# A change to a kernel

A Trainium2 kernel in Tile. Each change is traced through the code before it is run; then its result is given, and at the end why.

## The reference

~~~python
import numpy as np
import jax
import jax.numpy as jnp
def _softmax(x, axis=-1):
    return jax.nn.softmax(x, axis=axis)
def _gelu(x):
    return jax.nn.gelu(x, approximate=True)
def _silu(x):
    return jax.nn.silu(x)
def _sigmoid(x):
    return jax.nn.sigmoid(x)
def _layernorm(x, axis=-1, eps=1e-05):
    m = jnp.mean(x, axis=axis, keepdims=True)
    v = jnp.var(x, axis=axis, keepdims=True)
    return (x - m) / jnp.sqrt(v + eps)
def _scatter_add(tgt, idx, src, axis=0):
    return tgt.at[idx].add(src)
def _segment_sum(src, seg, n):
    return jax.ops.segment_sum(src, seg, n)
kernel_name = 'mk_prb_d1_jaxref_r4_309c20'
def setup_inputs(seed: int=0):
    np.random.seed(seed)
    _w = jnp.asarray
    def _L0_attn_setup():
        import jax, jax.numpy as jnp
        import numpy as np
        B, T, C = (8, 256, 512)
        def wkv(time_decay, time_first, k, v):
            w = -jnp.exp(time_decay)
            u = time_first
            b, t, c = k.shape
            k_t = jnp.transpose(k, (1, 0, 2))
            v_t = jnp.transpose(v, (1, 0, 2))
            def step(carry, kv):
                p, q, o = carry
                kt, vt = kv
                no = jnp.maximum(o, u + kt)
                A = jnp.exp(o - no)
                Bc = jnp.exp(u + kt - no)
                y = (A * p + Bc * vt) / (A * q + Bc)
                no2 = jnp.maximum(w + o, kt)
                A2 = jnp.exp(w + o - no2)
                B2 = jnp.exp(kt - no2)
                return ((A2 * p + B2 * vt, A2 * q + B2, no2), y)
            init = (jnp.zeros((b, c), k.dtype), jnp.zeros((b, c), k.dtype), jnp.full((b, c), -1e+38, k.dtype))
            _, y = jax.lax.scan(step, init, (k_t, v_t))
            return jnp.transpose(y, (1, 0, 2))
        key = jax.random.key(seed)
        k1, k2, k3, k4, k5 = jax.random.split(key, 5)
        x = jax.random.normal(k1, (B, T, C), dtype=jnp.float32)
        W_rvk = jax.random.normal(k2, (3 * C, C), dtype=jnp.float32) / np.sqrt(C).astype(np.float32)
        W_out = jax.random.normal(k3, (C, C), dtype=jnp.float32) / np.sqrt(C).astype(np.float32)
        time_decay = jax.random.normal(k4, (C,), dtype=jnp.float32) * 0.1
        time_first = jax.random.normal(k5, (C,), dtype=jnp.float32) * 0.1
        return {'x': x, 'W_rvk': W_rvk, 'W_out': W_out, 'time_decay': time_decay, 'time_first': time_first}
    _L0_attn_in = _L0_attn_setup()
    def _L0_ffn_setup():
        import jax, jax.numpy as jnp
        import numpy as np
        B, S, H = (2, 512, 512)
        INTER = 256
        N_ROUTED = 8
        ZERO = 4
        TOTAL = N_ROUTED + ZERO
        TOP_K = 2
        SCALE = 1.5
        key = jax.random.key(seed)
        k0, k1, k2, k3, k4, k5 = jax.random.split(key, 6)
        w = 0.02
        return {'hidden_states': jax.random.normal(k0, (B, S, H), jnp.float32), 'classifier_w': jax.random.normal(k1, (TOTAL, H), jnp.float32) * w, 'e_score_correction_bias': jax.random.normal(k2, (TOTAL,), jnp.float32) * w, 'gate_w': jax.random.normal(k3, (N_ROUTED, INTER, H), jnp.float32) * w, 'up_w': jax.random.normal(k4, (N_ROUTED, INTER, H), jnp.float32) * w, 'down_w': jax.random.normal(k5, (N_ROUTED, H, INTER), jnp.float32) * w}
    _L0_ffn_in = _L0_ffn_setup()
    _d = {'L0_attn_x': _L0_attn_in['x'], 'L0_attn_W_rvk': _L0_attn_in['W_rvk'], 'L0_attn_W_out': _L0_attn_in['W_out'], 'L0_attn_time_decay': _L0_attn_in['time_decay'], 'L0_attn_time_first': _L0_attn_in['time_first'], 'L0_ffn_classifier_w': _L0_ffn_in['classifier_w'], 'L0_ffn_e_score_correction_bias': _L0_ffn_in['e_score_correction_bias'], 'L0_ffn_gate_w': _L0_ffn_in['gate_w'], 'L0_ffn_up_w': _L0_ffn_in['up_w'], 'L0_ffn_down_w': _L0_ffn_in['down_w']}
    _x0 = _d['L0_attn_x']
    _d['L0_attn_x'] = jax.random.normal(jax.random.fold_in(jax.random.key(seed), 1), (1, 2048, 512), dtype=_x0.dtype)
    del _x0
    return _d
def reference(L0_attn_x, L0_attn_W_rvk, L0_attn_W_out, L0_attn_time_decay, L0_attn_time_first, L0_ffn_classifier_w, L0_ffn_e_score_correction_bias, L0_ffn_gate_w, L0_ffn_up_w, L0_ffn_down_w):
    def _L0_attn_ref(x, W_rvk, W_out, time_decay, time_first):
        import jax, jax.numpy as jnp
        import numpy as np
        B, T, C = (8, 256, 512)
        def wkv(time_decay, time_first, k, v):
            w = -jnp.exp(time_decay)
            u = time_first
            b, t, c = k.shape
            k_t = jnp.transpose(k, (1, 0, 2))
            v_t = jnp.transpose(v, (1, 0, 2))
            def step(carry, kv):
                p, q, o = carry
                kt, vt = kv
                no = jnp.maximum(o, u + kt)
                A = jnp.exp(o - no)
                Bc = jnp.exp(u + kt - no)
                y = (A * p + Bc * vt) / (A * q + Bc)
                no2 = jnp.maximum(w + o, kt)
                A2 = jnp.exp(w + o - no2)
                B2 = jnp.exp(kt - no2)
                return ((A2 * p + B2 * vt, A2 * q + B2, no2), y)
            init = (jnp.zeros((b, c), k.dtype), jnp.zeros((b, c), k.dtype), jnp.full((b, c), -1e+38, k.dtype))
            _, y = jax.lax.scan(step, init, (k_t, v_t))
            return jnp.transpose(y, (1, 0, 2))
        rvk = jnp.einsum('btc,dc->btd', x, W_rvk)
        r, v, k = jnp.split(rvk, 3, axis=-1)
        y = jax.nn.sigmoid(r) * wkv(time_decay, time_first, k, v)
        return jnp.einsum('btc,dc->btd', y, W_out)
    def _L0_ffn_ref(hidden_states, classifier_w, e_score_correction_bias, gate_w, up_w, down_w):
        import jax, jax.numpy as jnp
        import numpy as np
        B, S, H = (2, 512, 512)
        INTER = 256
        N_ROUTED = 8
        ZERO = 4
        TOTAL = N_ROUTED + ZERO
        TOP_K = 2
        SCALE = 1.5
        x = hidden_states
        total = classifier_w.shape[0]
        n_routed = gate_w.shape[0]
        logits = jnp.einsum('bsh,eh->bse', x, classifier_w)
        probs = jax.nn.softmax(logits, axis=-1)
        biased = probs + e_score_correction_bias
        _, idx = jax.lax.top_k(biased, TOP_K)
        rw = jnp.take_along_axis(probs, idx, axis=-1) * SCALE
        w_full = jnp.sum(jax.nn.one_hot(idx, total, dtype=x.dtype) * rw[..., None], axis=-2)
        g = jnp.einsum('bsh,eih->bsei', x, gate_w)
        u = jnp.einsum('bsh,eih->bsei', x, up_w)
        act = jax.nn.silu(g) * u
        expert_out = jnp.einsum('bsei,ehi->bseh', act, down_w)
        out = jnp.einsum('bse,bseh->bsh', w_full[..., :n_routed], expert_out)
        out = out + x * jnp.sum(w_full[..., n_routed:], axis=-1, keepdims=True)
        return out
    x = L0_attn_x
    xn = _layernorm(x, axis=-1)
    x = x + _L0_attn_ref(xn, L0_attn_W_rvk, L0_attn_W_out, L0_attn_time_decay, L0_attn_time_first) + _L0_ffn_ref(xn, L0_ffn_classifier_w, L0_ffn_e_score_correction_bias, L0_ffn_gate_w, L0_ffn_up_w, L0_ffn_down_w)
    return x
~~~

## The kernel

This version passes the check below. Parts that the changes do not touch are left out, as marked.

~~~python
from contextlib import ExitStack
import numpy as np
import concourse.bass as bass
import concourse.tile as tile
from concourse import mybir
from concourse._compat import with_exitstack
from concourse.masks import make_identity, make_upper_triangular
F32 = mybir.dt.float32
BF16 = mybir.dt.bfloat16
I32 = mybir.dt.int32
U16 = mybir.dt.uint16
AF = mybir.ActivationFunctionType
ALU = mybir.AluOpType
AX = mybir.AxisListType
SP = mybir.EngineType.SP
P = 128
T = 2048
C = 512
CC = C // P
TB = 512
NTB = T // TB
NJ = TB // P
NT = T // P
E = 8
ET = 12
INTER = 256
IC = INTER // P
# ... lines 28 to 31 left out
MIXED = 2
GROUP = 32
TILES = 23
MIXED_AT = (3, 7)
MAX_TILES = 40
FAR = 8192.0
NV = 5
HALF = TB // 2
QW = 32
@with_exitstack
def layer(ctx: ExitStack, tc: tile.TileContext, x, w_rvk, w_out, decay, first, cls, ebias, gu, down, out):
    nc = tc.nc
    def pool(name, bufs, **kw):
        return ctx.enter_context(tc.tile_pool(name=name, bufs=bufs, **kw))
    const = pool("const", 1)
    keep = pool("keep", 1)
    xyp = pool("xy", 5)
# ... lines 49 to 52 left out
    small = pool("small", 2)
    kvp = pool("kv", 5)
# ... lines 55 to 61 left out
    ps_mm, ps_gu, ps_tr = (
        early.enter_context(tc.tile_pool(name=name, bufs=2, **psum)) for name in ("ps_mm", "ps_gu", "ps_tr")
    )
    banks = {}
    def change_banks():
        early.close()
        for name, n in (("gu", 1), ("p2", 1), ("p1", 2), ("p3", 1), ("pr", 1)):
            banks[name] = pool(f"ps_{name}", n, **psum)
    def bank(name, label, shape=(TB,)):
        return banks[name].tile([P, *shape], F32, tag=name, name=label)
    routing = ExitStack()
    rp = routing.enter_context(tc.tile_pool(name="route", bufs=1))
    xs = dram.tile([T, C], F32, tag="xs", name="xs")
    xt = {}
    def load_x(b):
        if b < 3:
            t = ewp.tile([P, NJ, C], F32, tag="gw", name=f"x{b}")
        else:
            t = xyp.tile([P, NJ, C], F32, tag="xy", name=f"x{b}")
        for j in range(NJ):
            i = b * NJ + j
            nc.sync.dma_start(t[:, j, :], x[i * P : (i + 1) * P, :])
            xt[i] = t[:, j, :]
    wrvk_sb = {}
    def load_w(n):
        wrvk_sb[n] = keep.tile([P, CC, C], F32, tag=f"wrvk{n}", name=f"wrvk{n}")
        nc.sync.dma_start(wrvk_sb[n], w_rvk[n])
    load_x(0)
    load_w(2)
    cls_sb = const.tile([P, CC, QW], F32, tag="cls", name="cls_sb")
# ... lines 92 to 97 left out
    bias_sb = const.tile([P, ET], F32, tag="bias", name="bias_sb")
    nc.sync.dma_start(bias_sb, ebias.partition_broadcast(P))
    wdec = const.tile([P, CC], F32, tag="wdec", name="wdec")
    nc.sync.dma_start(wdec, decay)
    first_sb = const.tile([P, CC], F32, tag="first", name="first_sb")
# ... lines 103 to 105 left out
    def store_xn(b):
        for j in range(NJ):
            i = b * NJ + j
            nc.sync.dma_start(xs[i * P : (i + 1) * P, :], xt[i])
    ones = const.tile([P, P], BF16, tag="ones", name="ones")
# ... lines 111 to 113 left out
    def begin_output():
        nc.gpsimd.tensor_copy(spare[:, 1:2], mx[:, 0:1])
        for b in range(NTB):
            bs = slice(b * TB, (b + 1) * TB)
            nc.gpsimd.dma_start(out[bs, :], x[bs, :])
        nc.gpsimd.dma_start(out[T:, :], blank)
    ident = const.tile([P, P], F32, tag="ident", name="ident")
    make_identity(nc, ident)
    eps_sb = const.tile([P, 2], F32, tag="eps", name="eps_sb")
    nc.gpsimd.memset(eps_sb[:, 0:1], EPS)
    halves = const.tile([P, 2, ET], F32, tag="halves", name="halves")
    by_half = ident.rearrange("p (t c e) -> p t c e", t=2, c=2)
    nc.gpsimd.tensor_add(halves, by_half[:, :, 0, :ET], by_half[:, :, 1, :ET])
    before = const.tile([P, P], BF16, tag="before", name="before")
    make_upper_triangular(nc, before, 1.0, diag=False)
    rank = const.tile([P, ET], F32, tag="rank", name="rank")
    for n in range(ET):
        nc.gpsimd.memset(rank[:, n : n + 1], float(ET - n))
    def iota(shape, pattern, cm, tag, dt, base=0):
        i32 = rp.tile([P, *shape], I32, tag=f"{tag}_i", name=f"{tag}_i")
        nc.gpsimd.iota(i32, pattern=pattern, base=base, channel_multiplier=cm)
        t = const.tile([P, *shape], dt, tag=tag, name=tag)
# ... lines 136 to 138 left out
    tiles128 = iota([MAX_TILES, 2], [[P, MAX_TILES], [0, 2]], 0, "tiles128", BF16)
    tiles_f = iota([MAX_TILES], [[P, MAX_TILES]], 0, "tiles_f", F32)
    number = iota([MIXED], [[1, MIXED]], 0, "number", F32, 1)
    expert = iota([E], [[1, E]], 0, "expert", F32)
    tok_j = iota([2, NT // 2, 2], [[0, 2], [2, NT // 2], [1, 2]], 0, "tok_j", BF16, 1)
    tok_p = iota([1], [[0, 1]], 1, "tok_p", F32)
    spare = iota([2], [[0, 2]], 1, "spare", F32, T + P)
    vals = rp.tile([P, 2, NT // 2, NV, 2], BF16, tag="vals", name="vals")
    nc.gpsimd.tensor_copy(vals[:, :, :, 0, :], tok_j)
    nc.gpsimd.tensor_copy(
        vals[:, :, :, 1, :], tok_p.unsqueeze(1).unsqueeze(2).to_broadcast([P, 2, NT // 2, 2])
    )
    one8 = rp.tile([P, E], F32, tag="one8", name="one8")
    nc.gpsimd.memset(one8, 1.0)
    hotb = rp.tile([P, NT + 1, E], BF16, tag="hotb", name="hotb")
    nc.gpsimd.memset(hotb[:, NT, :], 0.0)
    state = []
    for c in range(CC):
        s = const.tile([P, 5], F32, tag=f"state{c}", name=f"state{c}")
        nc.gpsimd.memset(s, 0.0)
        nc.gpsimd.memset(s[:, 0:1], O_INIT)
        state.append(s)
    nc.scalar.activation(eps_sb[:, 1:2], eps_sb[:, 0:1], AF.Sqrt)
    mv = const.tile([P, NT, 2], F32, tag="mv", name="mv")
    rstd = const.tile([P, NT], F32, tag="rstd", name="rstd")
# ... lines 164 to 207 stand in the diff
        for k in range(2):
            for q in range(4):
                t, h = q // 2, q % 2
                nc.tensor.matmul(
                    lg[q * QW : (q + 1) * QW, :],
                    cls_sb[:, 2 * h + k, :],
                    xnT[b][:, 2 * h + k, t * HALF : (t + 1) * HALF],
                    start=(k == 0),
                    stop=(k == 1),
                    tile_position=(0, q * QW),
                )
        lgs[b] = rows.tile([P, HALF], F32, tag="rb", name=f"lgs{b}")
        nc.scalar.copy(lgs[b], lg)
    def add_halves(b):
        block = pl[:, b * NJ : (b + 1) * NJ, :].rearrange("p (t j) e -> p t j e", t=2)
# ... lines 223 to 226 left out
    yT, kvr = {}, {}
    def project(b, c, parts=(("k", 2), ("v", 1), ("r", 0))):
        n = f"{b}_{c}"
        for name, m in parts:
            ps = ps_mm.tile([P, TB], F32, tag="mm", name=f"p{name}{n}")
            for k in range(CC):
                nc.tensor.matmul(
                    ps,
                    wrvk_sb[m][:, k, c * P : (c + 1) * P],
                    xnT[b][:, k, :],
# ... lines 237 to 241 left out
            t = (erp if name == "r" else kvp).tile([P, TB], F32, tag=name, name=f"{name}{n}")
            if name == "r":
                nc.scalar.activation(t, ps, AF.Exp, scale=-1.0)
            else:
                nc.scalar.copy(t, ps)
            kvr[b, c, name] = t
            yield
    def scan(b, c):
        n = f"{b}_{c}"
        s = state[c]
        w, cf = wdec[:, c : c + 1], cfac[:, c : c + 1]
        k = kvr[b, c, "k"]
        if c == 0:
            yT[b] = xyp.tile([P, CC, TB], F32, tag="xy", name=f"yT{b}")
        obv = wk1.tile([P, 3, TB + 1], F32, tag="obv", name=f"obv{n}")
        nc.vector.tensor_copy(obv[:, :, 0:1], s[:, 0:3].unsqueeze(2))
        o, bs, bvs = (obv[:, m, 0:TB] for m in range(3))
        o2, b2, bv = (obv[:, m, 1 : TB + 1] for m in range(3))
        nc.vector.tensor_tensor_scan(o2, w.to_broadcast([P, TB]), k, s[:, 0:1], ALU.add, ALU.max)
        a2 = wk1.tile([P, TB], F32, tag="a2", name=f"a2{n}")
        nc.vector.scalar_tensor_tensor(a2, o, w, o2, ALU.add, ALU.subtract)
        nc.vector.tensor_sub(b2, k, o2)
        yield
        nc.scalar.activation(a2, a2, AF.Exp)
        nc.scalar.activation(b2, b2, AF.Exp)
        yield
        v = kvr[b, c, "v"]
        sums = wk1.tile([P, 2, TB], F32, tag="sums", name=f"sums{n}")
        sq, sp = sums[:, 0, :], sums[:, 1, :]
        nc.vector.tensor_tensor_scan(sq, bs, a2, s[:, 3:4], ALU.add, ALU.mult)
        nc.vector.tensor_mul(bv, b2, v)
        nc.vector.tensor_tensor_scan(sp, bvs, a2, s[:, 4:5], ALU.add, ALU.mult)
        er = kvr[b, c, "r"]
        if b > 0:
            nc.scalar.activation(er, er, AF.Exp, scale=-1.0)
        den, num = sq, a2
        if b + 1 < NTB:
            nc.vector.tensor_copy(s[:, 0:3].unsqueeze(2), obv[:, :, TB : TB + 1])
            nc.vector.tensor_copy(s[:, 3:5].unsqueeze(2), sums[:, :, TB - 1 : TB])
        nc.vector.scalar_tensor_tensor(den, b2, cf, sq, ALU.mult, ALU.add)
        nc.vector.scalar_tensor_tensor(den, er, 1.0, den, ALU.add, ALU.mult)
        nc.vector.scalar_tensor_tensor(num, bv, cf, sp, ALU.mult, ALU.add)
        yield
        for hs in (slice(0, HALF), slice(HALF, TB)):
            nc.vector.reciprocal(den[:, hs], den[:, hs])
            if hs.start == 0:
                yield
        nc.vector.tensor_mul(yT[b][:, c, :], num, den)
        yield
    wsum = {}
    left, owed = {}, []
    def weights(m, k):
        return wrvk_sb[m][:, 2 * k : 2 * k + 2, :]
# ... lines 295 to 304 left out
    def r_weights(k, n):
        both = wrvk_sb[0][:, 2 * k : 2 * k + 2, :].rearrange("p k (q w n) -> p k q w n", q=2, w=2)
        return both[:, :, :, 1 - n, :]
    def sum_r_weights(first):
        if first:
            for n in (2, 3, 4):
                rsum[n] = sump.tile([P, 2, 2, P], F32, tag=f"R{n}", name=f"R{n}")
            rsum[1] = r_weights(0, 1)
            nc.vector.tensor_sub(rsum[3], r_weights(1, 1), r_weights(0, 1))
            nc.vector.tensor_sub(rsum[1], r_weights(0, 1), r_weights(0, 0))
        else:
            nc.vector.tensor_add(rsum[2], rsum[3], r_weights(0, 0))
            nc.vector.tensor_sub(rsum[4], r_weights(1, 0), rsum[2])
# ... lines 318 to 354 left out
    def seven(b, c):
# ... lines 356 to 359 left out
        def place(pool_, name):
            kvr[b, c, name] = pool_.tile([P, TB], F32, tag=name, name=f"{name}{n}")
            return kvr[b, c, name]
        def multiply(ps, m, begin, end):
            a, w = factors(b, m)
            for k in range(2):
                nc.tensor.matmul(
# ... lines 367 to 371 left out
                    skip_group_check=True,
                )
        def add(dst, src):
# ... lines 375 to 420 left out
        nc.scalar.copy(k[:, HALF:], p1[:, :HALF])
        yield
        multiply(p3, 3, False, True)
        nc.scalar.copy(more[:, :HALF], p3[:, :HALF])
        owe(lambda: add(v, more))
        next_sums((4,))
        yield
    def sevens(b, c, with_r):
        n = f"{b}_{c}"
        t, ps = {}, {}
        def place(pool_, name, c_, role):
            t[role] = kvr[b, c_, name] = pool_.tile([P, TB], F32, tag=name, name=f"{name}{b}_{c_}")
            return t[role]
        def at(m):
            which = {2: "p2", 3: "p3", 5: "p3"}.get(m, "p1")
            if with_r and which != "p2":
# ... lines 437 to 440 left out
                return ps["pr"][:, h * HALF : (h + 1) * HALF]
            if m in (1, 2, 5):
                ps[which] = bank(which, f"{which}{'r' if with_r else ''}_{n}")
            return ps[which][:, :HALF]
        def multiply(m):
            dst = at(m)
# ... lines 447 to 453 left out
            for k in range(2):
                nc.tensor.matmul(
# ... lines 456 to 460 left out
                    skip_group_check=True,
# ... lines 462 to 467 left out
        pool_, k_at, v_at = (erp, ("r", c + 1), ("r", c)) if with_r else (kvp, ("k", c), ("v", c))
        def m1():
            src = multiply(1)
            nc.scalar.copy(place(pool_, *k_at, "k")[:, :HALF], src)
        def m6():
            src = multiply(6)
            nc.scalar.copy(place(pool_, *v_at, "v")[:, :HALF], src)
        def m5():
            src = multiply(5)
            t["more"] = five.tile([P, TB], F32, tag="more", name=f"more{'r' if with_r else ''}{n}")
            nc.scalar.copy(t["more"][:, HALF:], src)
        def m2():
            src = multiply(2)
            owe(lambda: nc.vector.tensor_add(t["k"][:, :HALF], t["k"][:, :HALF], src))
        def m7():
            src = multiply(7)
            nc.scalar.copy(t["v"][:, HALF:], src)
        def m4():
            src = multiply(4)
            nc.scalar.copy(t["k"][:, HALF:], src)
        def m3():
            src = multiply(3)
            nc.scalar.copy(t["more"][:, :HALF], src)
            owe(lambda: nc.vector.tensor_add(t["v"], t["v"], t["more"]))
        return {1: m1, 2: m2, 3: m3, 4: m4, 5: m5, 6: m6, 7: m7}, next_sums
    def pair(b, c):
        A, _ = sevens(b, c, False)
        B, next_sums = sevens(b, c + 1, False)
        R, _ = sevens(b, c, True)
        order = "A1 A5 R1 A6 A2 R5 A7 A3 R6 A4 B1 R2 B5 B6 R7 B3 B7 R3 B2 B4 R4".split()
        done = set()
        for name in order:
            while owed and owed[0][0] <= clock[0]:
                owed.pop(0)[1]()
            {"A": A, "B": B, "R": R}[name[0]][int(name[1])]()
            done.add(name)
# ... lines 504 to 508 left out
    clock = [0]
    def owe(work):
        owed.append((clock[0] + 2, work))
    def emit_owed(force=False):
        while owed and (force or not head):
            owed.pop(0)[1]()
    head = True
    units = [(b, c) for b in range(NTB) for c in range(CC)]
    LEAD = 2
    def whole(gen):
# ... lines 519 to 525 stand in the diff
            yield from seven(*units[u])
        change_banks()
        for b in range(1, NTB):
            for c in range(0, CC, 2):
                yield from pair(b, c)
        emit_owed()
    products = all_products()
# ... lines 533 to 541 stand in the diff
    for _ in range(26):
# ... lines 543 to 550 stand in the diff
        else:
# ... lines 552 to 560 stand in the diff
    def wide(tag, n=1):
        shape = [P, NT, ET] if n == 1 else [P, n, NT, ET]
        return rp.tile(shape, F32, tag=tag, name=tag)
    def narrow(tag):
        return rp.tile([P, NT], F32, tag=tag, name=tag)
    def per_expert(a):
        return a.unsqueeze(2).to_broadcast([P, NT, ET])
    def per_tile(a, n=ET):
        return a.unsqueeze(1).to_broadcast([P, NT, n])
    mx = narrow("mx")
    nc.vector.tensor_reduce(mx, pl, AX.X, ALU.max)
    probs = wide("probs")
    nc.vector.tensor_tensor(probs, pl, per_expert(mx), ALU.subtract)
# ... lines 574 to 577 left out
    nc.vector.tensor_reduce(sm, probs, AX.X, ALU.add)
    nc.vector.reciprocal(sm, sm)
    nc.vector.tensor_tensor(probs, probs, per_expert(sm), ALU.mult)
    biased = wide("biased")
    nc.vector.tensor_tensor(biased, probs, per_tile(bias_sb), ALU.add)
    hot = wide("hot", 2)
    def best(n):
        top = narrow("top")
        nc.vector.tensor_reduce(top, biased, AX.X, ALU.max)
        h = hot[:, n]
        nc.vector.tensor_tensor(h, biased, per_expert(top), ALU.is_equal)
        nc.vector.tensor_tensor(h, h, per_tile(rank), ALU.mult)
        at = narrow("at")
        nc.vector.tensor_reduce(at, h, AX.X, ALU.max)
        nc.vector.tensor_tensor(h, h, per_expert(at), ALU.is_equal)
    best(0)
    nc.vector.scalar_tensor_tensor(biased, hot[:, 0], LOW, biased, ALU.mult, ALU.add)
    best(1)
    nc.vector.tensor_add(hotb[:, :NT, :], hot[:, 0, :, :E], hot[:, 1, :, :E])
    fill(9)
    pc = ps_o.tile([P, NT + 1, E], F32, tag="o", name="pc")
    nc.tensor.matmul(
        pc, ones, hotb[:, NT, :].unsqueeze(1).to_broadcast([P, NT + 1, E]), start=True, stop=False
    )
    for j in range(NT):
        nc.tensor.matmul(
            pc[:, j + 1 :, :],
            ones,
            hotb[:, j, :].unsqueeze(1).to_broadcast([P, NT - j, E]),
# ... lines 607 to 609 left out
    nc.tensor.matmul(pc, before, hotb, start=False, stop=True)
    hot8 = rp.tile([P, 2, NT, E], F32, tag="hot8", name="hot8")
    nc.vector.tensor_copy(hot8, hot[:, :, :, :E])
    real = rp.tile([P, 2, NT], F32, tag="real", name="real")
    nc.vector.tensor_reduce(real, hot8, AX.X, ALU.add)
    far = rp.tile([P, 2, NT], F32, tag="far", name="far")
    nc.vector.tensor_scalar(far, real, -FAR, FAR, ALU.mult, ALU.add)
    nc.vector.tensor_tensor(hot, hot, probs.unsqueeze(1).to_broadcast([P, 2, NT, ET]), ALU.mult)
    wts = rp.tile([P, 2, NT], F32, tag="wts", name="wts")
    nc.vector.tensor_reduce(wts, hot[:, :, :, :E], AX.X, ALU.add)
# ... lines 620 to 625 left out
    def narrow8(tag, dt=F32):
        return rp.tile([P, E], dt, tag=tag, name=tag)
    sum_first_weights()
    up_i = narrow8("up_i", I32)
    nc.vector.tensor_scalar(up_i, pc[:, NT, :], GROUP - 1.0, 0.0, ALU.add, ALU.max)
    split_i = const.tile([P, 2, E], I32, tag="split_i", name="split_i")
    nc.vector.tensor_single_scalar(split_i[:, 0, :], up_i, 2 * T - P, ALU.bitwise_and)
    nc.vector.tensor_single_scalar(split_i[:, 1, :], up_i, P - GROUP, ALU.bitwise_and)
    split = rp.tile([P, 2, E], F32, tag="split", name="split")
    nc.vector.tensor_copy(split, split_i)
# ... lines 636 to 643 stand in the diff
    nc.vector.scalar_tensor_tensor(cand, rest_places, 0.0, taken[:, 1, :], ALU.is_gt, ALU.subtract)
    nc.vector.tensor_tensor_scan(turns[:, 0, :], one8, cand, 0.0, ALU.mult, ALU.add)
    nc.vector.scalar_tensor_tensor(taken[:, 0, :], turns[:, 0, :], float(MIXED), cand, ALU.is_le, ALU.mult)
    need = narrow8("need")
    nc.vector.tensor_sub(need, cand, taken[:, 0, :])
    nc.vector.scalar_tensor_tensor(need, need, float(P), whole_places, ALU.mult, ALU.add)
    ends = narrow8("ends")
    nc.vector.tensor_tensor_scan(ends, one8, need, float(MIXED * P), ALU.mult, ALU.add)
    base = narrow8("base")
    nc.vector.tensor_sub(base, ends, need)
    pos = rp.tile([P, NT, E], F32, tag="pos", name="pos")
    nc.vector.tensor_tensor(pos, pc[:, :NT, :], per_tile(base, E), ALU.add)
    there = rp.tile([P, 2, E], F32, tag="there", name="there")
    nc.vector.scalar_tensor_tensor(there[:, 0, :], turns[:, 0, :], -1.0, taken[:, 0, :], ALU.add, ALU.mult)
    nc.vector.scalar_tensor_tensor(
        there[:, 1, :], turns[:, 1, :], -GROUP / P, taken[:, 1, :], ALU.add, ALU.mult
    )
    mixed = narrow8("mixed")
    nc.vector.tensor_add(mixed, taken[:, 0, :], taken[:, 1, :])
# ... lines 663 to 666 left out
    nc.vector.scalar_tensor_tensor(here, there[:, 0, :], float(P), here, ALU.mult, ALU.subtract)
    moved = rp.tile([P, NT, E], F32, tag="moved", name="moved")
    nc.vector.tensor_tensor(moved, pc[:, :NT, :], per_tile(whole_places, E), ALU.is_ge)
    nc.vector.tensor_tensor(moved, moved, per_tile(here, E), ALU.mult)
    nc.vector.tensor_add(pos, pos, moved)
    picked = rp.tile([P, 2, NT, E], F32, tag="picked", name="picked")
    nc.vector.tensor_tensor(
        picked, hot8, pos.unsqueeze(1).to_broadcast([P, 2, NT, E]), ALU.mult
    )
    slot = rp.tile([P, 2, NT], F32, tag="slot", name="slot")
    nc.vector.tensor_reduce(slot, picked, AX.X, ALU.add)
    slot_i = const.tile([P, 2, NT], I32, tag="slot_i", name="slot_i")
    nc.vector.tensor_copy(slot_i, slot)
    low_i = rp.tile([P, 2, NT], I32, tag="low_i", name="low_i")
    nc.vector.tensor_single_scalar(low_i, slot_i, P - 1, ALU.bitwise_and)
    low = rp.tile([P, 2, NT], BF16, tag="low", name="low")
    nc.vector.tensor_copy(low, low_i)
    high_b = rp.tile([P, 2, NT], BF16, tag="high_b", name="high_b")
    nc.vector.tensor_sub(far, far, low)
    nc.vector.tensor_add(high_b, far, slot)
    def place_tiles():
        later = rp.tile([P, MAX_TILES, E - 1], F32, tag="later", name="later")
        nc.vector.tensor_tensor(
            later,
            tiles_f.unsqueeze(2).to_broadcast([P, MAX_TILES, E - 1]),
            ends[:, : E - 1].unsqueeze(1).to_broadcast([P, MAX_TILES, E - 1]),
            ALU.is_ge,
        )
        which = rp.tile([P, MAX_TILES + 1], F32, tag="which", name="which")
        nc.vector.tensor_reduce(which[:, :MAX_TILES], later, AX.X, ALU.add)
        nc.vector.tensor_scalar_mul(which[:, MAX_TILES:], ends[:, E - 1 :], 1.0 / P)
        which_i = const.tile([P, MAX_TILES + 1], I32, tag="which_i", name="which_i")
# ... lines 699 to 701 left out
    pi = ps_o.tile([P, NV, MAX_TILES], F32, tag="o", name="pi")
    fill(16)
# ... lines 704 to 706 left out
    tok0 = ewp.tile([P, H, NV, MAX_TILES, 2], BF16, tag="gw", name="tok0")
    tok1 = ewp.tile([P, H, NV, MAX_TILES, 2], BF16, tag="gw", name="tok1")
    lowhot = ewp.tile([P, NK // 2, P, 2], BF16, tag="gw", name="lowhot")
    for m, tok in enumerate((tok0, tok1)):
        ks = slice(m * H, (m + 1) * H)
        nc.vector.tensor_tensor(
            lowhot[:, ks],
            lane.unsqueeze(1).to_broadcast([P, H, P, 2]),
            in_pairs(low, m).unsqueeze(2).to_broadcast([P, H, P, 2]),
            ALU.is_equal,
        )
        hh = rp.tile([P, H, MAX_TILES, 2], BF16, tag="hh", name=f"hh{m}")
        nc.vector.tensor_tensor(
            hh,
            tiles128.unsqueeze(1).to_broadcast([P, H, MAX_TILES, 2]),
            in_pairs(high_b, m).unsqueeze(2).to_broadcast([P, H, MAX_TILES, 2]),
            ALU.is_equal,
        )
        nc.vector.tensor_tensor(
            tok,
            hh.unsqueeze(2).to_broadcast([P, H, NV, MAX_TILES, 2]),
            vals[:, m].unsqueeze(3).to_broadcast([P, H, NV, MAX_TILES, 2]),
            ALU.mult,
# ... lines 730 to 739 left out
        if m == 0:
            fill(2)
    which_i = place_tiles()
    emit(2)
    nc.vector.tensor_scalar_mul(wdec, wdec, -1.0)
    cfac = const.tile([P, CC], F32, tag="cfac", name="cfac")
    nc.vector.tensor_add(cfac, first_sb, wdec)
    nc.scalar.activation(cfac, cfac, AF.Exp)
    zero = rp.tile([P, 2, NT], F32, tag="zero", name="zero")
    nc.vector.tensor_reduce(zero, hot[:, :, :, E:], AX.X, ALU.add)
    zw = const.tile([P, NT], F32, tag="zw", name="zw")
    nc.vector.tensor_add(zw, zero[:, 0], zero[:, 1])
# ... lines 752 to 790 stand in the diff
        seq.insert(at, m)
    def column(i):
        return seq[i] if i < TILES else 0
    def is_mixed(i):
        return i < TILES and seq[i] < MIXED
    parts = [(i, h) for i in range(TILES) for h in range(1 + is_mixed(i))]
    ahead = [sum(p[0] < i for p in parts) for i in range(TILES + 1)]
    def gather(i, token=token_i):
        xg = gathered.tile([P, C], F32, tag="xg", name=f"xg{i}")
        nc.gpsimd.indirect_dma_start(
# ... lines 801 to 803 left out
            in_offset=bass.IndirectOffsetOnAxis(ap=token[:, column(i) : column(i) + 1], axis=0),
        )
        st.setdefault(i, {"w": [], "e": [], "d": []})["xg"] = xg
    def fetch(i, h=0, which=None):
        if which is None:
            k = column(i)
            which = owner_i[0:1, k, h : h + 1] if is_mixed(i) else which_i[0:1, k : k + 1]
        e = nc.values_load(
# ... lines 812 to 814 left out
            max_val=E - 1,
            skip_runtime_bounds_check_because="a sum of E - 1 comparisons, or a number of one expert",
        )
        w = ewp.tile([P, CC, 2 * INTER], F32, tag="gw", name=f"gw{i}_{h}")
        nc.sync.dma_start(w, gu[bass.ds(e, 1)].rearrange("o p c n -> p (o c) n"))
# ... lines 820 to 822 left out
    def fetch_down(i, h=0):
        d = ewp.tile([P, IC, C], F32, tag="dw", name=f"dw{i}_{h}")
# ... lines 825 to 831 left out
    def product(i, out_, lhs, rhs, c, last):
# ... lines 833 to 835 left out
        for g in range(P // GROUP):
            gs = slice(g * GROUP, (g + 1) * GROUP)
            nc.tensor.matmul(
                out_[gs],
                lhs[:, c, gs],
                rhs[g == P // GROUP - 1][:, c, :],
                start=(c == 0),
                stop=(c == last),
                tile_position=(0, g * GROUP),
            )
    def turn(i):
        pt = bank("gu", f"px{i}", (CC, P))
        for c in range(CC):
            nc.tensor.transpose(pt[:, c, :], st[i]["xg"][:, c * P : (c + 1) * P], ident)
        xgT = wk1.tile([P, CC, P], F32, tag="xgT", name=f"xgT{i}")
        nc.scalar.copy(xgT, pt)
        st[i]["xgT"] = xgT
    def flip(i):
        xp = wk1.tile([P, 2, C], U16, tag="xp", name=f"xp{i}")
        nc.scalar.copy(xp, st[i]["xg"].bitcast(U16).rearrange("p (c h) -> p h c", h=2))
# ... lines 856 to 858 left out
    def unite(i):
        xgT = wk1.tile([P, CC, P], F32, tag="xgT", name=f"xgT{i}")
        nc.scalar.copy(
# ... lines 862 to 865 left out
    def up(i, cs):
        if 0 in cs:
            st[i]["pg"] = bank("gu", f"pg{i}", (2, INTER))
        pg = st[i]["pg"]
        xgT, w = st[i]["xgT"], st[i]["w"]
        for c in cs:
# ... lines 872 to 874 left out
            rs = slice(c * P, (c + 1) * P)
# ... lines 876 to 883 left out
    def activate(i):
# ... lines 885 to 887 left out
        nc.vector.scalar_tensor_tensor(act, act, 1.0, pg[:, 0, :], ALU.add, ALU.mult)
# ... lines 889 to 892 left out
    def turn_act(i):
        pt = ps_o.tile([P, IC, P], F32, tag="o", name=f"pa{i}")
# ... lines 895 to 899 left out
    def finish(i, weight=wplace, to=to_i):
# ... lines 901 to 917 left out
        else:
            scatter(slice(0, P), to[:, k : k + 1])
        del st[i]
    held = []
    def scatter_held():
        while held:
            held.pop()()
# ... lines 925 to 943 left out
    def read_xn(b, js=range(NJ)):
        if b >= NTB - 2:
            t = ewp.tile([P, NJ, C], F32, tag="gw", name=f"xrows{b}")
        for j in js:
            i = b * NJ + j
# ... lines 949 to 953 left out
    def read_out(b):
        t = xyp.tile([P, NJ, C], F32, tag="xy", name=f"orows{b}")
        for j in range(NJ):
            i = b * NJ + j
            orows[i] = t[:, j, :]
            nc.sync.dma_start(orows[i], out[i * P : (i + 1) * P, :])
            nc.vector.scalar_tensor_tensor(
                orows[i], xrows[i], zw[:, i : i + 1], orows[i], ALU.mult, ALU.add
            )
    def accumulate():
        for n in added:
            nc.gpsimd.dma_start(out[n * P : (n + 1) * P, :], xrows[n], accum_op=ALU.add)
        added.clear()
    def attention(b, js=range(NJ)):
        for j in js:
            i = b * NJ + j
            if i >= (NTB - 2) * NJ - 2 and (j >= 2 if i in orows else j % 2 == 1):
# ... lines 971 to 973 left out
            if i == NT - 1:
                for h, ph in enumerate((po, bank("p3", "pw_last"))):
                    hs = slice(h * C // 2, (h + 1) * C // 2)
                    for c in range(CC):
                        nc.tensor.matmul(
                            ph[:, : C // 2],
                            yT[b][:, c, j * P : (j + 1) * P],
                            wout_sb[:, c, hs],
# ... lines 982 to 985 left out
                    nc.vector.tensor_add(orows[i][:, hs], orows[i][:, hs], ph[:, : C // 2])
                    nc.sync.dma_start(out[i * P : (i + 1) * P, hs], orows[i][:, hs])
# ... lines 988 to 1000 left out
            else:
                nc.vector.scalar_tensor_tensor(
                    xrows[i], xrows[i], zw[:, i : i + 1], po, ALU.mult, ALU.add
                )
                added.append(i)
                if j % 2 == 1 and i < (NTB - 2) * NJ - 2:
# ... lines 1007 to 1010 left out
    gather(0)
    gather(1)
    which_late = const.tile([P, 1], I32, tag="which_late", name="which_late")
    nc.gpsimd.tensor_copy(which_late[0:1, :], which_i[0:1, column(1) : column(1) + 1])
    gather(2)
    fetch(0)
    fetch(1, 0, which_late[0:1, 0:1])
    for i in range(2):
        fetch_down(i)
# ... lines 1020 to 1051 stand in the diff
        if m in after:
            b, j = after[m]
            group = attention(b, [j])
            plan(CC * m * one - 16, read_xn, b, [j])
            plan(CC * (m + 1) * one + 1, group)
        else:
            group = products
        for k in range(CC):
            plan((CC * m + k) * one, group)
    last = max(set(range(groups)) - set(after))
    plan(CC * (last + 1) * one + 1, products)
    spread = (total - 12) / TILES
    for i in range(TILES):
        plan(4 + spread * i, first_half, i, TILES)
        plan(4 + spread * (i + 0.6), second_half, i, TILES)
    plan(6 + spread * (TILES - 1), read_xn, NTB - 2)
    plan(7 + spread * TILES, read_xn, NTB - 1)
    plan(3 + spread * TILES, finish, TILES - 1)
    for _, work in sorted(table, key=lambda entry: entry[0]):
        todo = next(work, None)
# ... lines 1072 to 1075 left out
    count = nc.values_load(
        which_i[0:1, MAX_TILES : MAX_TILES + 1],
        min_val=0,
        max_val=MAX_TILES,
        skip_runtime_bounds_check_because="a sum of E counts of at most 16, with 4096 places in all",
    )
    with tc.If(count > TILES):
        with tc.For_i(TILES, MAX_TILES, 1) as i:
            cols = {}
            for name, a, dt in (
                ("which", which_i, I32), ("token", token_i, I32), ("to", to_i, I32), ("weight", wplace, F32)
            ):
                cols[name] = small.tile([P, 1], dt, tag=f"col_{name}", name=f"col_{name}")
                nc.vector.tensor_copy(cols[name], a[:, bass.ds(i, 1)])
            gather(TILES, cols["token"])
            fetch(TILES, 0, cols["which"][0:1, 0:1])
# ... lines 1092 to 1095 left out
            finish(TILES, cols["weight"], cols["to"])
# ... lines 1097 to 1102 left out
):
    import concourse.bacc as bacc
# ... lines 1105 to 1109 left out
    gate = arr(L0_ffn_gate_w).reshape(E, INTER, CC, P).transpose(0, 3, 2, 1)
    up = arr(L0_ffn_up_w).reshape(E, INTER, CC, P).transpose(0, 3, 2, 1)
    laid = {
        "x": arr(L0_attn_x).reshape(T, C),
        "w_rvk": arr(L0_attn_W_rvk).reshape(3, C, CC, P).transpose(0, 3, 2, 1),
        "w_out": rows(L0_attn_W_out),
        "decay": arr(L0_attn_time_decay).reshape(CC, P).T,
        "first": arr(L0_attn_time_first).reshape(CC, P).T,
        "cls": np.pad(rows(L0_ffn_classifier_w), ((0, 0), (0, 0), (0, QW - ET))),
        "ebias": arr(L0_ffn_e_score_correction_bias),
# ... lines 1120 to 1126 stand in the diff
        arrays[f"in_{name}_dram"] = a
        args.append(
            nc.dram_tensor(f"in_{name}_dram", a.shape, mybir.dt.from_np(a.dtype), kind="ExternalInput").ap()
        )
    args.append(nc.dram_tensor("out_0_dram", (T + P, C), F32, kind="ExternalOutput").ap())
    with tile.TileContext(nc) as tc:
        layer(tc, *args)
    r = run_bass_kernel_spmd(nc, [arrays], core_ids=[0])
    return r.results[0]["out_0_dram"][:T].reshape(1, T, C)
~~~

## The check

Each version is built for the chip and then run in the instruction-level simulator with its race detector on. The run must end, and the outputs must be finite and agree with the reference within bounds. A version can fail by a data race, a semaphore race, a deadlock, NaN or inf, wrong values, a read of memory that it has not written, or a refusal by the build. The simulator fills memory that was never written with NaN and refuses most reads of bytes that still belong to an earlier tile. Tile gives a tile its slot at its first write; tiles of one tag take their slots in the order in which the code first writes them, while other ready work may be reordered; a deadlock over slots is found when the kernel is built.

## Change 1, to the kernel above

~~~diff
--- before.py
+++ after.py
@@ -164,44 +164,66 @@
     shift = const.tile([P, NT], F32, tag="shift", name="shift")
     xnT = {}
     pl = ps_o.tile([P, NT, ET], F32, tag="o", name="pl")
-    def norm(b):
-        js = slice(b * NJ, (b + 1) * NJ)
-        for j in range(NJ):
+    def norm(b, js=range(NJ)):
+        n = len(js)
+        at = slice(b * NJ + js[0], b * NJ + js[0] + n)
+        tag = f"{b}_{js[0]}"
+        for j in js:
             i = b * NJ + j
             st = small.tile([P, 6], F32, tag="st", name=f"st{i}")
             nc.vector.bn_stats(st, xt[i])
             nc.vector.bn_aggr(mv[:, i, :], st)
-        var = mv[:, js, 1]
-        ve = small.tile([P, NJ], F32, tag="ve", name=f"ve{b}")
+        var = mv[:, at, 1]
+        ve = small.tile([P, n], F32, tag="ve", name=f"ve{tag}")
         nc.vector.tensor_scalar_add(ve, var, EPS)
-        sd = small.tile([P, NJ], F32, tag="sd", name=f"sd{b}")
+        sd = small.tile([P, n], F32, tag="sd", name=f"sd{tag}")
         nc.scalar.activation(sd, var, AF.Sqrt, bias=eps_sb[:, 0:1])
-        r0 = small.tile([P, NJ], F32, tag="r0", name=f"r0{b}")
+        r0 = small.tile([P, n], F32, tag="r0", name=f"r0{tag}")
         nc.vector.reciprocal(r0, sd)
-        sq = small.tile([P, NJ], F32, tag="sq", name=f"sq{b}")
+        sq = small.tile([P, n], F32, tag="sq", name=f"sq{tag}")
         nc.vector.tensor_mul(sq, r0, r0)
         nc.vector.tensor_mul(sq, sq, ve)
         nc.vector.tensor_scalar(sq, sq, -0.5, 1.5, ALU.mult, ALU.add)
-        nc.vector.tensor_mul(rstd[:, js], r0, sq)
-        nc.vector.scalar_tensor_tensor(shift[:, js], mv[:, js, 0], -1.0, rstd[:, js], ALU.mult, ALU.mult)
-        for j in range(NJ):
+        nc.vector.tensor_mul(rstd[:, at], r0, sq)
+        nc.vector.scalar_tensor_tensor(shift[:, at], mv[:, at, 0], -1.0, rstd[:, at], ALU.mult, ALU.mult)
+        for j in js:
             i = b * NJ + j
             t, r = xt[i], rstd[:, i : i + 1]
             if j % 2 == 0:
                 nc.vector.tensor_scalar(t, t, mv[:, i, 0:1], r, ALU.subtract, ALU.mult)
             else:
                 nc.scalar.activation(t, t, AF.Identity, bias=shift[:, i : i + 1], scale=r)
-        store_xn(b)
-    def turn_block(b):
-        xnT[b] = xyp.tile([P, CC, TB], F32, tag="xy", name=f"xnT{b}")
+        if js[-1] == NJ - 1:
+            store_xn(b)
+    def turn_block(b, js=range(NJ)):
+        if js[0] == 0:
+            xnT[b] = xyp.tile([P, CC, TB], F32, tag="xy", name=f"xnT{b}")
+        cols = slice(js[0] * P, (js[-1] + 1) * P)
         for c in range(CC):
             if c % 2 == 0:
-                pt = ps_tr.tile([P, TB], F32, tag="tr", name=f"pt{b}_{c}")
+                pt = ps_tr.tile([P, TB], F32, tag="tr", name=f"pt{b}_{c}_{js[0]}")
             else:
-                pt = ps_gu.tile([P, TB], F32, tag="gu", name=f"pt{b}_{c}")
-            for j in range(NJ):
+                pt = ps_gu.tile([P, TB], F32, tag="gu", name=f"pt{b}_{c}_{js[0]}")
+            for j in js:
                 nc.tensor.transpose(pt[:, j * P : (j + 1) * P], xt[b * NJ + j][:, c * P : (c + 1) * P], ident)
-            nc.scalar.copy(xnT[b][:, c, :], pt)
+            nc.scalar.copy(xnT[b][:, c, cols], pt[:, cols])
+    first_k = {}
+    def half_k(c, h):
+        if h == 0:
+            first_k[c] = ps_mm.tile([P, TB], F32, tag="mm", name=f"pk0_{c}")
+        hs = slice(h * HALF, (h + 1) * HALF)
+        for k in range(CC):
+            nc.tensor.matmul(
+                first_k[c][:, hs],
+                wrvk_sb[2][:, k, c * P : (c + 1) * P],
+                xnT[0][:, k, hs],
+                start=(k == 0),
+                stop=(k == CC - 1),
+                skip_group_check=True,
+            )
+        if h == 1:
+            kvr[0, c, "k"] = kvp.tile([P, TB], F32, tag="k", name=f"k0_{c}")
+            nc.scalar.copy(kvr[0, c, "k"], first_k[c])
     lgs = {}
     def logits(b):
         lg = ps_tr.tile([P, HALF], F32, tag="tr", name=f"lg{b}")
@@ -519,7 +541,7 @@
         for _ in gen:
             pass
     def all_products():
-        for name, m in (("k", 2), ("v", 1), ("r", 0)):
+        for name, m in (("v", 1), ("r", 0)):
             for u in range(LEAD):
                 yield from project(*units[u], ((name, m),))
         for u in range(LEAD, CC):
@@ -533,9 +555,9 @@
     def fill(n):
         for _ in range(n):
             next(products, None)
-    def emit(n):
+    def emit(n, at=0):
         for _ in range(n):
-            owed.pop(0)[1]()
+            owed.pop(at)[1]()
     manual = ExitStack()
     manual.enter_context(tc.manual_schedule())
     warm = ps_mm.tile([P, TB], F32, tag="mm", name="warm")
@@ -543,8 +565,13 @@
         nc.tensor.matmul(
             warm, ones, ones.unsqueeze(1).to_broadcast([P, TB // P, P]), start=True, stop=True
         )
-    norm(0)
-    turn_block(0)
+    early_js, late_js = range(NJ // 2), range(NJ // 2, NJ)
+    norm(0, early_js)
+    turn_block(0, early_js)
+    norm(0, late_js)
+    half_k(0, 0)
+    half_k(1, 0)
+    turn_block(0, late_js)
     for b in range(NTB):
         if b + 1 < NTB:
             norm(b + 1)
@@ -552,9 +579,14 @@
             sum_weights()
             for n in range(1, 5):
                 sum_tokens(0, n)
-        fill(1 if b else 2)
+        if b == 0:
+            half_k(0, 1)
+        else:
+            fill(1)
         logits(b)
-        fill(1 if b else 3)
+        if b == 0:
+            half_k(1, 1)
+        fill(1)
         if b + 1 < NTB:
             turn_block(b + 1)
         add_halves(b)
@@ -636,8 +668,8 @@
     whole_places, rest_places = split[:, 0, :], split[:, 1, :]
     single = narrow8("single")
     nc.vector.tensor_single_scalar(single, rest_places, float(GROUP), ALU.is_equal)
-    turns = rp.tile([P, 2, E], F32, tag="turns", name="turns")
-    taken = rp.tile([P, 2, E], F32, tag="taken", name="taken")
+    turns = const.tile([P, 2, E], F32, tag="turns", name="turns")
+    taken = const.tile([P, 2, E], F32, tag="taken", name="taken")
     nc.vector.tensor_tensor_scan(turns[:, 1, :], one8, single, 0.0, ALU.mult, ALU.add)
     nc.vector.scalar_tensor_tensor(taken[:, 1, :], turns[:, 1, :], float(MIXED), single, ALU.is_le, ALU.mult)
     cand = narrow8("cand")
@@ -752,39 +784,42 @@
     nc.vector.tensor_scalar_mul(zw, zw, SCALE)
     pis = rp.tile([P, NV, MAX_TILES], F32, tag="pis", name="pis")
     nc.vector.tensor_copy(pis, pi)
-    token = rp.tile([P, MAX_TILES], F32, tag="token", name="token")
+    token = const.tile([P, MAX_TILES], F32, tag="token", name="token")
     nc.vector.scalar_tensor_tensor(token, pis[:, 0], float(P), pis[:, 1], ALU.mult, ALU.add)
     token_i = const.tile([P, MAX_TILES], I32, tag="token_i", name="token_i")
     nc.vector.tensor_scalar(token_i, token, -float(P), 0.0, ALU.add, ALU.max)
-    empty = rp.tile([P, MAX_TILES], F32, tag="empty", name="empty")
+    empty = const.tile([P, MAX_TILES], F32, tag="empty", name="empty")
     nc.vector.tensor_scalar(empty, token, float(P), spare[:, 0:1], ALU.is_lt, ALU.mult)
     to_i = const.tile([P, MAX_TILES], I32, tag="to_i", name="to_i")
     nc.vector.scalar_tensor_tensor(to_i, token, -float(P), empty, ALU.add, ALU.add)
     wplace = const.tile([P, MAX_TILES], F32, tag="wplace", name="wplace")
     nc.vector.tensor_add(wplace, pis[:, 3], pis[:, 4])
     nc.vector.tensor_add(wplace, wplace, pis[:, 2])
-    late = rp.tile([P, 1 + MIXED], F32, tag="late", name="late")
-    nc.vector.tensor_single_scalar(late[:, 0:1], tok_p, float(P - GROUP), ALU.is_ge)
-    nc.vector.tensor_add(late[:, 1:], token[:, :MIXED], empty[:, :MIXED])
-    nc.vector.tensor_scalar(late[:, 1:], late[:, 1:], spare[:, 0:1], late[:, 0:1], ALU.subtract, ALU.mult)
-    late_i = const.tile([P, MIXED], I32, tag="late_i", name="late_i")
-    nc.vector.tensor_scalar(late_i, late[:, 1:], spare[:, 0:1], -float(P), ALU.add, ALU.add)
-    turn8 = rp.tile([P, 2, E], F32, tag="turn8", name="turn8")
-    nc.vector.tensor_mul(turn8, turns, taken)
-    owns = rp.tile([P, MIXED, 2, E], F32, tag="owns", name="owns")
-    nc.vector.tensor_tensor(
-        owns,
-        turn8.unsqueeze(1).to_broadcast([P, MIXED, 2, E]),
-        number.unsqueeze(2).unsqueeze(3).to_broadcast([P, MIXED, 2, E]),
-        ALU.is_equal,
-    )
-    nc.vector.tensor_tensor(
-        owns, owns, expert.unsqueeze(1).unsqueeze(2).to_broadcast([P, MIXED, 2, E]), ALU.mult
-    )
-    owner = rp.tile([P, MIXED, 2], F32, tag="owner", name="owner")
-    nc.vector.tensor_reduce(owner, owns, AX.X, ALU.add)
-    owner_i = const.tile([P, MIXED, 2], I32, tag="owner_i", name="owner_i")
-    nc.vector.tensor_copy(owner_i, owner)
+    def mixed_tiles():
+        nonlocal late_i, owner_i
+        late = const.tile([P, 1 + MIXED], F32, tag="late", name="late")
+        nc.vector.tensor_single_scalar(late[:, 0:1], tok_p, float(P - GROUP), ALU.is_ge)
+        nc.vector.tensor_add(late[:, 1:], token[:, :MIXED], empty[:, :MIXED])
+        nc.vector.tensor_scalar(late[:, 1:], late[:, 1:], spare[:, 0:1], late[:, 0:1], ALU.subtract, ALU.mult)
+        late_i = const.tile([P, MIXED], I32, tag="late_i", name="late_i")
+        nc.vector.tensor_scalar(late_i, late[:, 1:], spare[:, 0:1], -float(P), ALU.add, ALU.add)
+        turn8 = const.tile([P, 2, E], F32, tag="turn8", name="turn8")
+        nc.vector.tensor_mul(turn8, turns, taken)
+        owns = const.tile([P, MIXED, 2, E], F32, tag="owns", name="owns")
+        nc.vector.tensor_tensor(
+            owns,
+            turn8.unsqueeze(1).to_broadcast([P, MIXED, 2, E]),
+            number.unsqueeze(2).unsqueeze(3).to_broadcast([P, MIXED, 2, E]),
+            ALU.is_equal,
+        )
+        nc.vector.tensor_tensor(
+            owns, owns, expert.unsqueeze(1).unsqueeze(2).to_broadcast([P, MIXED, 2, E]), ALU.mult
+        )
+        owner = const.tile([P, MIXED, 2], F32, tag="owner", name="owner")
+        nc.vector.tensor_reduce(owner, owns, AX.X, ALU.add)
+        owner_i = const.tile([P, MIXED, 2], I32, tag="owner_i", name="owner_i")
+        nc.vector.tensor_copy(owner_i, owner)
+    late_i = owner_i = None
     st = {}
     seq = list(range(MIXED, TILES))
     for m, at in enumerate(MIXED_AT):
@@ -1020,32 +1055,32 @@
         fetched["w"] += 1
         fetched["d"] += 1
     fill(4)
+    emit(3)
+    sum_r_weights(True)
     emit(1)
-    stages = [scan(*u) for u in units]
-    next(stages[0])
-    emit(2)
-    fill(4)
+    emit(1, 1)
+    sum_r_weights(False)
     emit(1)
-    sum_r_weights(True)
+    mixed_tiles()
     head = False
-    fill(4)
+    fill(8)
     turn(0)
     flip(1)
-    sum_r_weights(False)
-    DONE = 11 + 9 + 16 + 2 + 12
-    STEPS = 2 * 3 * CC + 11 * (CC - LEAD) + 21 * (len(units) - CC) // 2
-    UNIT = 17.05
-    after = {10: (0, 0), 12: (0, 1), 16: (0, 2), 18: (0, 3), 28: (1, 0), 30: (1, 1), 37: (1, 2), 38: (1, 3)}
+    stages = [scan(*u) for u in units]
+    DONE = 7 + 9 + 16 + 2 + 12
+    STEPS = 2 * 2 * CC + 11 * (CC - LEAD) + 21 * (len(units) - CC) // 2
+    UNIT = 16.85
+    after = {10: (0, 0), 12: (0, 1), 16: (0, 2), 18: (0, 3), 27: (1, 0), 29: (1, 1), 36: (1, 2), 37: (1, 3)}
     groups = -(-(STEPS - DONE) // CC) + len(after)
     total = groups * 3.43 + TILES * 5.2
     table = []
     def plan(at, what, *args):
         table.append((at, iter([(what, *args)]) if args else what))
-    for at in (0, 2.5, 7, 8.5):
+    for at in (-1, 3, 5, 10, 12):
         plan(at, stages[0])
     for u in range(1, len(units)):
         for at in (0, 5, 7.5, 12, 14):
-            plan((u - 1) * UNIT + 9 + at, stages[u])
+            plan((u - 1) * UNIT + 12 + at, stages[u])
     plan(3, gather, 3)
     one = total / groups / CC
     for m in range(groups):
@@ -1120,7 +1155,7 @@
         "gu": np.concatenate([gate, up], axis=3),
         "down": arr(L0_ffn_down_w).reshape(E, C, IC, P).transpose(0, 3, 2, 1),
     }
-    nc = bacc.Bacc("TRN2", target_bir_lowering=False, num_devices=1, dynamic_dma_scratch_size=8192)
+    nc = bacc.Bacc("TRN2", target_bir_lowering=False, num_devices=1, dynamic_dma_scratch_size=4096)
     arrays, args = {}, []
     for name, a in laid.items():
         a = np.ascontiguousarray(a)
~~~

### Trace

1. The hunks, in order.
- `norm`, `turn_block` take `js`; tags `ve`, `sd`, `r0`, `sq` get shape `[P, n]`; `store_xn` runs when `js[-1] == NJ - 1`. New `half_k` writes `first_k[c]` (`ps_mm`, tag `mm`, 2 slots) and `kvr[0, c, "k"]` (tag `k`).
- `all_products` drops the `k` projections of units 0 and 1.
- `emit` pops index `at` of `owed`.
- Block 0 is normed and turned in halves, with `half_k(0, 0)`, `half_k(1, 0)` before `turn_block(0, late_js)`.
- The loop adds `half_k(0, 1)`, `half_k(1, 1)` and changes the fills.
- `turns`, `taken`, `token`, `empty` move from `rp` to `const`.
- The mixed-tile block becomes `mixed_tiles()`, tiles in `const`.
- Fills, emits, `sum_r_weights` and `scan` are reordered; `DONE`, `STEPS`, `UNIT`, `after` and plan times change.
- `dynamic_dma_scratch_size` goes from 8192 to 4096.

2. Split norm. `early_js` gives `at = 0:2`, `late_js` gives `at = 2:4`. `store_xn(0)` comes in the second call, after all four `xt` are normalised. `turn_block(0, early_js)` transposes and copies columns 0:256; the late call takes fresh `pt` tiles and handles 256:512. `half_k(c, 0)` reads `xnT[0][:, k, 0:256]` only, written by the early call. No unwritten column is read.

3. PSUM bits in `half_k`. `first_k[c]` is 512 fp32, one bank. Half 0 runs k = 0..3 and ends before half 1 starts. The Trainium skill, PSUM — Partial Sum Buffer, states that a first matmul clears the written-bits of the bank but not the data. Half 1 overwrites 256:512 at k = 0 and adds at k = 1..3; columns 0:256 keep their finished sums, since no matmul touches them again. The copy reads 512 valid columns.

4. Slots of tag `mm`. `warm` has no printed reader after its matmuls. `pk0_0` and `pk0_1` take both slots; transposes and `logits(0)` use `tr` and `gu`. `half_k(0, 1)` frees `pk0_0` and `half_k(1, 1)` frees `pk0_1` before `fill(1)` asks for `pv0_0`. No cycle arises here.

5. Step counts. Before: loop fills 2+3+2+2+2 = 11, matching `DONE = 11 + ...`. After: 1+2+2+2 = 7, matching. Old `STEPS` opens with `2 * 3 * CC` = 24, although `project`, as printed, yields once per part, giving 6. The products run through `next(products, None)`, so an overcount is harmless. Real steps fell by 2, `STEPS` by 8 and `DONE` by 4. Real remaining steps: before 6+22+126−50 = 104, if `pair` yields 21 times and `seven` 11; after 4+22+126−46 = 106.

6. Planned steps. `STEPS - DONE` = 16+22+126−46 = 118, so 30 product groups, 120 calls, plus one. Before: 172−50 = 122, 31 groups. 121 calls cover 106 steps. The disagreement of 24 against 6 may lie in lines 237 to 241, which are left out; with a yield per matmul as well, each part gives at least 4 steps and `2 * 2 * CC` = 16 is exact for 4. With four steps per part the old loop's 11 fills cover under three parts. The hunk replaces 2+3 fills with two `half_k` calls and one fill, removing 4 fills while 8 steps leave.

7. Position in the generator under that count. With 4 steps per part, the new head is 16 steps, `seven(0,2)` occupies 17 to 27 and `seven(0,3)` 28 to 38. `change_banks` falls at step 39. At the emits the count is 7+9+16+2+4 = 38, so both `seven` calls are complete. In the old code `seven` ran 25 to 46; at the first emit the count was 11+9+16+2+4 = 42, then 46, then 50. The new stream is therefore four steps further on at that first emit.

8. Sums before `seven`. The first `seven` step is number 17, inside `fill(16)`; the count is 16 after `fill(9)`. `sum_first_weights()` is traced before `fill(16)`. Old: 20 after `fill(9)`, `seven` from 25. The constants fit this boundary exactly, so the weight sums are written before their first read.

9. The list `owed`. With `head` true nothing drains except `emit`. Old pops: 2, then 1+2+1 = 4, six in all by step 46. New pops: 2, then 3+1+1+1 = 6, eight by step 38. Old step 46 and new step 38 are the same point, the end of `seven(0,3)`. Does the list hold eight? The old code could leave entries for `pair` or `emit_owed`. `emit(1, 1)` with two entries left and a final `emit(1)` fit a list of exactly eight. Most of the `owe` calls of `seven` are in lines 375 to 420, left out. The first `emit(2)` now comes at step 34, seven steps into `seven(0,3)`, against old 38, three steps in; more entries exist, not fewer.

10. Slots under the delayed scan. `next(stages[0])` used to precede `fill(4)`; it now follows `fill(8)`. Tag `k` has 5 slots: units 0 to 3 hold four. `fill(8)` runs A1 A5 R1 A6 A2 R5 A7 A3, placing `k1_0` and `v1_0`, the fifth slots. The old code ran four of these before the table. B1, step 11 of `pair`, needs a sixth `k`; `k0_0` is released by `tensor_sub(b2, k, o2)`, planned at −1. B6, step 14, needs `v0_0`. One is about (38·3.43+119.6)/38/4 = 1.64; step 14 is table call 6, at about 8.2, and stage 3 of the scan is planned at 5. R1 places an `r` tile before any scan in both versions; R6, step 9, is at time 0 here, ahead of the read of `er` at 5, while the old code had it at about 6.5 against 2.5. The slot count of `erp` is left out.

11. `mixed_tiles`. It reads `token`, `empty`, `turns`, `taken`, `tok_p`, `spare`, `number`, `expert`, all in `const`. `fetch(0)`, `fetch(1)` and `finish` of non-mixed tiles precede or avoid `owner_i`: `seq` starts 2, 3, 4, with mixed tiles at 3 and 7, planned in the table. The names are bound in time.

12. Space. `const` grows by about 160+160+64+64+128+64 bytes plus padding, and 4 KiB of scratch is returned. The build has room. The Trainium skill, Debugging Trainium Hangs, lists too many descriptors for the carveout on the Pool queue as a cause of hangs. `begin_output` copies 512 rows per DMA from GpSimd; the ring capacity at 4096 is something the Trainium skill does not say.

13. Weighing. No printed line produces a certain fault. The open risks are the sixth `r` tile against the delayed scan, the halved scratch, and the order of owed additions. The riskiest new access is the two-half accumulation in `first_k[c]`, closed by half 0 ending before half 1 begins and by the single copy under `if h == 1`. The forecast is a pass.

Verdict before the run: it passes the check (chance of passing: 62 in 100).

### Result

The version passed the check.

## Why change 1 passed

A near version gave wrong values:

~~~text
output 0 (1, 2048, 512): relative error 1.122e-01 (under 2e-2 is asked for); farthest at (0, 1020, 287): 0.36087384819984436 for 3.672545909881592
~~~

From that version to this one:

~~~diff
--- before.py
+++ after.py
@@ -1071,5 +1071,5 @@
     STEPS = 2 * 2 * CC + 11 * (CC - LEAD) + 21 * (len(units) - CC) // 2
     UNIT = 16.85
-    after = {10: (0, 0), 12: (0, 1), 16: (0, 2), 18: (0, 3), 28: (1, 0), 30: (1, 1), 37: (1, 2), 38: (1, 3)}
+    after = {10: (0, 0), 12: (0, 1), 16: (0, 2), 18: (0, 3), 27: (1, 0), 29: (1, 1), 36: (1, 2), 37: (1, 3)}
     groups = -(-(STEPS - DONE) // CC) + len(after)
     total = groups * 3.43 + TILES * 5.2
~~~

The weakest place was the table `after`, because its keys are visited only through `for m in range(groups):` and `if m in after:`. The rule comes from the code: a key at or above `groups` is skipped silently.

Before the change, `STEPS` = 24+22+126 = 172 and `DONE` = 50. That gave 31 product groups and `groups` = 31+8 = 39, so key 38 was in range, which protected the old table. After the change, `STEPS` = 16+22+126 = 164 and `DONE` = 46. That gives 30 product groups and `groups` = 38, so m ends at 37. The line that keeps it right ends in `36: (1, 2), 37: (1, 3)}`.

The near version kept `38: (1, 3)`. Neither `attention(b, [j])` nor `read_xn` is then planned there for tile i = 1·4+3 = 7, rows 896 to 1023. The message puts the farthest element at row 1020, inside that tile. The value is finite, since `begin_output` had copied `x` into `out`; those rows likely lack the attention product and the `zw` term.

The PSUM halves in `half_k` hold because half 0 ends before half 1 starts; the Trainium skill, PSUM — Partial Sum Buffer, states that a first matmul clears written-bits, not data. The chip was not run.

The trace in hindsight. Step 10 errs in one clause: by its own count R1 did not come before every scan in the old code, where `next(stages[0])` was traced ahead of the last `fill(4)`, which holds R1; there R1 preceded only the scan's read of `er`. Steps 3, 4, 7 and 9 carried the forecast, and their main counts hold. No step tested the keys of `after` against `groups`, although step 6 counted 30 product groups and step 10 used 38; step 13 named `first_k[c]` as the riskiest place instead.

Step 5's "fell by 2" and "106" rested on left-out lines; the constants give 8 and 118, the basis of step 7. Step 9 inferred eight owed entries from partly left-out `owe` calls, and step 10 lacked the slot count of `erp`.

The run settles, for the build and the simulator, the sixth `r` tile, the pops from `owed` and the 4096 scratch. The scratch on a chip: not run.

To carry over. When a change alters constants that set a loop bound such as `groups`, recompute the bound and check that every key of a table looked up inside that loop, such as `after`, still lies below it. A key out of range drops its work without any error.
